# A change to a kernel

A Trainium2 kernel in raw Bass. Each change is traced through the code before it is run; then its result is given, and at the end why.

## The inputs

From the reference program:

~~~python
kernel_name = 'mk_xattn_seq_d2_seqx_r4_9b0c7c'
~~~

The reference program's inputs, by name, type and shape:

~~~text
x: float32 [16, 256, 256]
ctx_1024: float32 [16, 77, 256]
mask_BxS_ff1: float32 [16, 256]
L0_xattn_sa_wq: float32 [256, 256]
L0_xattn_sa_wk: float32 [256, 256]
L0_xattn_sa_wv: float32 [256, 256]
L0_xattn_sa_wo: float32 [256, 256]
L0_xattn_ca_wq: float32 [256, 256]
L0_xattn_ca_wk: float32 [256, 256]
L0_xattn_ca_wv: float32 [256, 256]
L0_xattn_ca_wo: float32 [256, 256]
L0_xattn_ff_w1: float32 [1024, 256]
L0_xattn_ff_b1: float32 [1024]
L0_xattn_ff_w2: float32 [256, 1024]
L0_xattn_ff_b2: float32 [256]
L0_xattn_ln1_g: float32 [256]
L0_xattn_ln1_b: float32 [256]
L0_xattn_ln2_g: float32 [256]
L0_xattn_ln2_b: float32 [256]
L0_xattn_ln3_g: float32 [256]
L0_xattn_ln3_b: float32 [256]
L1_xattn_Wq: float32 [256, 256]
L1_xattn_bq: float32 [256]
L1_xattn_Wk: float32 [256, 256]
L1_xattn_bk: float32 [256]
L1_xattn_Wv: float32 [256, 256]
L1_xattn_bv: float32 [256]
L1_xattn_Wg: float32 [512, 256]
L1_xattn_bg: float32 [256]
~~~

## The kernel

This version passes the check below. Parts that the changes do not touch are left out, as marked.

~~~python
from contextlib import ExitStack
import concourse.bass as bass
from concourse import mybir
F32 = mybir.dt.float32
F32R = mybir.dt.float32r
BF16 = mybir.dt.bfloat16
I32 = mybir.dt.int32
ACT = mybir.ActivationFunctionType
ALU = mybir.AluOpType
AX = mybir.AxisListType
P = 128
B = 16
# ... lines 13 to 37 left out
def atleast(eng, s, v):
    if not (isinstance(v, int) and v <= 0):
        eng.wait_ge(s, v)
# ... lines 41 to 53 left out
def placed(nc, ctx, t, name, shape, ty):
    t.place[name] = -(-nc.sbuf_base // 32) * 32
# ... lines 56 to 62 left out
def context_products(nc, ctx, sem, t, a, sw, d):
# ... lines 64 to 83 left out
    at = lambda n, s, ty, place: nc.alloc_sbuf_tensor_at("x_" + n, s, ty, offset=t.place[place])
    vs = [at(f"vs{i}", [P, H, 2 * DH], F32, place) for i, place in enumerate(("raw_ca_wq", "raw_ca_wo"))]
    vv = [at(f"vv{i}", [P, 2, 2 * D], F32R, place) for i, place in enumerate(("ca_wq0", "ca_wo0"))]
# ... lines 87 to 335 left out
def causal_cross_feed_gated(nc, ctx, sem, t, wq, wk, wv, wo, x_dram, xT_dram, b1, b2, ln1, ln2, ln3, d, w1_dram, w2_dram, out):
# ... lines 337 to 340 left out
    U, V, VS = 12, 8, 6
    NU = U * B
# ... lines 343 to 368 left out
    pair = [ps(f"pair{i}", 1024) for i in range(2)]
    stps, avps = [v[:, 0:512] for v in pair], [v[:, 512:1024] for v in pair]
    misc = ps("misc", 1024)
    bank0, bank1 = misc[:, 0:512], misc[:, 512:1024]
    at = lambda n, s, ty, place, off=0: nc.alloc_sbuf_tensor_at("c_" + n, s, ty, offset=t.place[place] + off)
    half = H * S
    z1, z2 = (at(n, [P, QT, D], F32, x) for n, x in (("z1", "x0"), ("z2", "x1")))
    skx = [v[:].rearrange("p h s -> p (h s)")[:, 0:H * SC].rearrange("p (h s) -> p h s", h=H) for v in sk]
    vc = [v[0:SC, 0] for v in vpad]
    cxh, cxl = at("xh", [P, KT, S], F32R, "a_xh0"), at("xl", [P, KT, S], F32R, "a_xl0")
    fxh = [at("fxh0", [P, KT, S], F32R, "a_xh1"), at("fxh1", [P, KT, S], F32R, "a_pT4")]
    fxl = [at("fxl0", [P, KT, S], F32R, "a_xl1"), at("fxl1", [P, KT, S], F32R, "a_pT5")]
    cparts = [at(f"parts{i}", [P, 3, KT, S], BF16, f"a_parts{i}") for i in range(2)]
    crest = at("rest", [P, KT, S], F32, "a_rest")
    cq, co = t.next_split
    raw_w = [at(f"raw{i}", [P, 2, 512], F32, f"a_sk{i}", half) for i in range(NSTK)]
    hidden_rows = [at(f"hidden{i}", [P, 4, S], F32R, f"a_sk{i}", half) for i in range(NSTK)]
    hh = lambda m: hidden_rows[m // 4][:, m % 4, :]
    hl = lambda m: hidden_rows[2 + m // 4][:, m % 4, :]
    w1_at = [["swq0", "swq1", "swk0", "swk1"], ["swv0", "swv1", "raw_ca_wq", "raw_ca_wo"]]
    w2_at = [[(f"a_vpad{p}", half // 2) for p in range(4)], [("a_parts0", 6 * S * KT), ("a_parts1", 6 * S * KT), ("a_rest", 4 * S * KT), ("a_tr1", 0)]]
    w1_parts = [[at(f"w1_{a}{p}", [P, 512], F32R, w1_at[a][p]) for p in range(4)] for a in range(2)]
    w2_parts = [[at(f"w2_{a}{p}", [P, 512], F32R, *w2_at[a][p]) for p in range(4)] for a in range(2)]
    w1 = lambda a, kt, m: w1_parts[a][2 * kt + m // 4][:, m % 4 * P:(m % 4 + 1) * P]
    w2 = lambda a, m: w2_parts[a][m // 2][:, m % 2 * D:(m % 2 + 1) * D]
    pieces = [(raw_w[p // 2][:, p % 2], p // 2, w1_parts[0][p][:], w1_parts[1][p][:]) for p in range(4)]
    pieces += [(raw_w[2 + p // 2][:, p % 2], 2 + p // 2, w2_parts[0][p][:], w2_parts[1][p][:]) for p in range(4)]
    hid = [at(f"hid{i}", [P, S], F32, "a_o1", 4 * S * i) for i in range(2)] + [at("hid2", [P, S], F32, "a_on1")]
    s_ps, st_ps, av_ps, hy, qm, down = sps[0], stps[0], avps[0], bank0, bank1, sps[1]
    up = [stps[1], avps[1]]
    gsb = lambda n, s, ty: ctx.enter_context(nc.sbuf_tensor("g_" + n, s, ty))
    gat = lambda n, s, ty, place, off=0: nc.alloc_sbuf_tensor_at("g_" + n, s, ty, offset=t.place[place] + off)
    quarter, row_bytes = 4 * KT * S, -(-8 * SCE // 32) * 32
    gvv = [gat(f"vv{i}", [SCE, 2, 2 * D], F32R, *p) for i, p in enumerate((("a_sq0", 0), ("a_sq0", half), ("a_sq1", 0)))]
    wqg = gat("wqg", [P, 2, KT, D], F32R, "a_sq1", half)
    gxh = [gat(f"xh{i}", [P, KT, S], F32R, *p) for i, p in enumerate((("a_sq2", 0), ("a_sq2", 2 * quarter), ("a_sq3", 0)))]
    gxl = [gat(f"xl{i}", [P, KT, S], F32R, *p) for i, p in enumerate((("a_sq2", quarter), ("a_sq2", 3 * quarter), ("a_sq3", quarter)))]
    gate = [gat(f"gate{i}", [P, QT, D], F32, "a_sq3", (2 + i) * quarter) for i in range(2)]
    gz = [gat(f"z{i}", [P, QT, D], F32, "a_sk0", i * quarter) for i in range(2)]
    fold = [gat(f"fold{i}", [P, 2, KT, SCE], F32R, "a_sk1", i * 8 * KT * SCE) for i in range(ND)]
    gated = [gat(f"gated{i}", [P, QT, D], F32, "a_sk2", i * quarter) for i in range(2)]
    fin = [gat(f"fin{i}", [P, QT, D], F32, "a_sk3", i * quarter) for i in range(2)]
    cb = [gat(f"cb{i}", [2, SCE], F32R, "a_xh0", i * row_bytes) for i in range(ND)]
    pth, ptl = (gat(n, [SCE, QT, P], F32R, "a_xl0", i * 4 * QT * P) for i, n in enumerate(("pth", "ptl")))
    p_sb = [gat(f"p{i}", [P, QT, SCE], F32, "a_parts0", i * row_bytes) for i in range(2)]
    onef, one = gat("onef", [2, P], F32, "a_rest", 0), gat("one", [2, P], F32R, "a_rest", 4 * P)
    nmr, half_mask = gsb("nmr", [P, NT], F32), gsb("half_mask", [P, NT], F32)
    nmax, sums, rec = (gsb(n, [P, QT], F32) for n in ("nmax", "sums", "rec"))
    sc, pt = sps[0], bank1
    turned_rows = lambda c: bank1 if c < LONE_H else bank0
    xo = lambda c: pair[0] if c < LONE_XO else pair[(c - LONE_XO + 1) % 2]
    stacks_dead = lambda eng, i: eng.wait_ge(c_st, V * (B - NSTK + i + 1))
    x_loaded = [sem("x_loaded") for _ in range(2)]
    res_loaded = [sem("res_loaded") for _ in range(2)]
    stacked = [sem("stacked") for _ in range(NSTK)]
    shifted = [sem("shift_rows") for _ in range(2)]
    raw_loaded = sem("a_next_weights")
    nm_made, sk_ones, v_ones = sem("a_max_zeroed"), sem("a_stack_ones"), sem("a_value_ones")
    names = ("xh", "xl", "qk", "p1", "r1", "p2", "p3", "v", "vev", "score", "max", "mt", "mh", "ml", "scoreT", "exp", "sel",
             "av", "tr", "rc", "on", "nt", "oh", "ol", "y", "res", "stat", "agg", "wh", "wl", "root")
    (s_xh, s_xl, s_qk, s_p1, s_r1, s_p2, s_p3, s_v, s_vev, s_s, s_max, s_mt, s_mh, s_ml, s_st, s_exp, s_sel, s_av, s_tr, s_rc,
     s_on, s_nt, s_oh, s_ol, s_y, s_res, s_stat, s_agg, s_wh, s_wl, s_root) = (sem("a_" + n) for n in names)
    c_loaded = [sem("feed_weights") for _ in range(4)]
    c_stacked = [sem("c_stacked") for _ in range(NSTK)]
    c_shifted = [sem("c_shift_rows") for _ in range(2)]
    c_wh, c_wl = sem("c_weight_high"), sem("c_weight_low")
    names = ("z", "zr", "h", "ht", "xh", "xl", "q", "p1", "r1", "p2", "p3", "score", "max", "mt", "mh", "ml", "scoreT", "exp",
             "av", "tr", "rc", "on", "nt", "oh", "ol", "y", "res", "stat", "agg", "dev", "z2", "z2r", "h2", "ht2",
             "kept", "fxh", "fxl", "up", "hh", "hid", "hl", "down", "fres", "fstat", "fagg", "rest_dev", "fdev")
    (c_z, c_zr, c_h, c_ht, c_xh, c_xl, c_q, c_p1, c_r1, c_p2, c_p3, c_s, c_max, c_mt, c_mh, c_ml, c_st, c_exp, c_av, c_tr,
     c_rc, c_on, c_nt, c_oh, c_ol, c_y, c_res, c_stat, c_agg, c_dev, c_z2, c_z2r, c_h2, c_ht2,
     c_kept, c_fxh, c_fxl, c_up, c_hh, c_hid, c_hl, c_down, c_fres, c_fstat, c_fagg, c_rest_dev, c_fdev) = (sem("c_" + n) for n in names)
    g_wqg, g_row = sem("g_weights"), sem("g_row")
    g_fold, g_value = [sem("g_fold") for _ in range(ND)], [sem("g_values") for _ in range(ND)]
    stored = [sem("out_stored") for _ in range(2)]
    names = ("nmr", "half", "onef", "one", "pad", "z", "zg", "h", "ht", "xh", "xl", "sc", "max", "exp", "rec", "p", "pt", "pth", "ptl",
             "gates", "xo", "fact", "gated", "fin")
    (g_nmr, g_half, g_onef, g_one, g_pad, g_z, g_zg, g_h, g_ht, g_xh, g_xl, g_sc, g_max, g_exp, g_rec, g_p, g_pt, g_pth, g_ptl,
     g_gates, g_xo, g_fact, g_gated, g_fin) = (sem("g_" + n) for n in names)
    real = lambda b: 0 <= b < B
# ... lines 449 to 461 stand in the diff
        for v in range(V):
            order.append((CROSS, m, v))
            order += steps[v * len(steps) // V:(v + 1) * len(steps) // V]
    order += [(GATED, e, k) for e in range(11, B + 3) for k in range(GV)]
    def score_unit(u):
        if u < 4:
            return 0, range(4 * u, 4 * u + 4), P
        return 1, range(2 * (u - 4), 2 * (u - 4) + 2), S
    def turned_unit(u):
        r, i = divmod(u, 3)
        if i < 2:
            return 0, range(4 * r + 2 * i, 4 * r + 2 * i + 2), 0
        return 1, range(4 * r, 4 * r + 4), P
    def out_slot(c):
        return (c + 3, 4) if c == B - 1 else (c + 3, 10)
    outs_before, q_before, m_before = {}, {}, {}
    outs = qs = ms = 0
    for stage, n, s in order:
        if stage == CAUSAL and real(n - 3) and (n, s) == out_slot(n - 3):
            q_before[n - 3], m_before[n - 3] = qs, ms
            outs += 1
        if stage == CROSS and s == 0 and real(n + 2):
            outs_before["q", n + 2] = outs
            qs += 1
        if stage == CROSS and s == 6 and real(n):
            outs_before["m", n] = outs
            ms += 1
    with nc.Block() as block:
        @block.sync
        def _(sp):
            def load_x(c):
                atleast(sp, s_xl, c - 1)
                sp.dma_start(x[c % 2][:], xT_dram[c].rearrange("(k p) s -> p k s", p=P)).then_inc(x_loaded[c % 2], 16)
            def load_stacks(c):
                sp.wait_ge(s_p3, c + 1)
                atleast(sp, s_st, U * (c - NSTK + 1))
                q, k, done = sq[c % NSTK], sk[c % NSTK], stacked[c % NSTK]
                src = parts[c % 2]
                row = 0
                for term, n in ((0, 3), (1, 2), (2, 1)):
                    for i in range(n):
                        sp.dma_start(q[row + i:row + n * DH:n].rearrange("r h s -> r (h s)"),
                                     src[:, 0, term].rearrange("p k s -> p (k s)")).then_inc(done, 16)
                        sp.dma_start(k[row + i:row + n * DH:n].rearrange("r h s -> r (h s)"),
                                     src[:, 1, i].rearrange("p k s -> p (k s)")).then_inc(done, 16)
                    row += n * DH
            def load_keys(c):
                if c < NSTK:
                    sp.wait_ge(s_st, U * (B - NSTK + c + 1))
                atleast(sp, c_st, V * (c - NSTK + 1))
                row = 0
                for n in (3, 2, 1):
                    for term in range(n):
                        sp.dma_start(skx[c % NSTK][row + term:row + n * DH:n].rearrange("r h s -> r (h s)"),
                                     d.kc[:, term, c].rearrange("(d e) x -> d e x", d=DH)).then_inc(c_stacked[c % NSTK], 16)
                    row += n * DH
            def load_values(c):
                if c < NSTK:
                    sp.wait_ge(s_av, 4 * (B - NSTK + c + 1))
                atleast(sp, c_av, 4 * (c - NSTK + 1))
                sp.dma_start(vc[c % NSTK].rearrange("p h c -> p (h c)"), d.vc[c * SC:(c + 1) * SC]).then_inc(c_stacked[c % NSTK], 16)
            def load_feed_weights(i):
                rows = slice(i * P, (i + 1) * P) if i < KT else slice((i - KT) * 4 * P, (i - KT + 1) * 4 * P)
                src = (w1_dram if i < KT else w2_dram)[rows].rearrange("(k p) c -> p k c", p=P)
                sp.dma_start(raw_w[i][:].rearrange("p a b -> p (a b)").rearrange("p (k c) -> p k c", k=src.shape[1]), src).then_inc(c_loaded[i], 16)
            def load_queries(c):
                sp.wait_ge(c_p3, c + 1)
                row = 0
                for term, n in ((0, 3), (1, 2), (2, 1)):
                    for i in range(n):
                        sp.dma_start(sq[c % NSTK][row + i:row + n * DH:n].rearrange("r h s -> r (h s)"),
                                     cparts[c % 2][:, term].rearrange("p k s -> p (k s)")).then_inc(c_stacked[c % NSTK], 16)
                    row += n * DH
            for n in range(-2, B):
                if real(n + 4):
                    load_x(n + 4)
                if real(n + 2):
                    load_stacks(n + 2)
                    if n == 4:
                        for v in (*t.vv_stored, *t.vs_stored):
                            sp.wait_ge(v, 16 * (t.value_tiles // 2))
                        for w, src in t.next_weights:
                            sp.dma_start(w[:], src).then_inc(raw_loaded, 16)
                    sp.dma_start(t.res[:, QT * (n + 2):QT * (n + 2) + QT, :], x_dram[n + 2]).then_inc(res_loaded[n % 2], 16)
            for c in range(B):
                if c < NSTK:
                    load_keys(c)
                    load_values(c)
                if c >= NSTK:
                    load_keys(c)
                    load_values(c)
                load_queries(c)
                if c < NSTK:
                    load_feed_weights(c)
            def load_gated(c):
                if c == 0:
                    stacks_dead(sp, 1)
                    sp.wait_ge(c_q, B)
                if c >= ND:
                    sp.wait_ge(g_sc, c - ND + 1)
                sp.dma_start(f32(fold[c % ND][:].rearrange("p x k s -> p (x k s)")), d.fold[:, c]).then_inc(g_fold[c % ND], 16)
                sp.dma_start(f32(cb[c % ND][:]), d.cb[0, c * 2 * SCE:(c + 1) * 2 * SCE].rearrange("(x s) -> x s", x=2)).then_inc(g_fold[c % ND], 16)
                if c >= ND:
                    sp.wait_ge(g_xo, c - ND + 1)
                sp.dma_start(f32(gvv[c % ND][0:SC].rearrange("p x c -> p (x c)")), d.vv[c * SC:(c + 1) * SC]).then_inc(g_value[c % ND], 16)
            def store(c):
                sp.wait_ge(g_fin, c + 1)
                sp.dma_start(out[c], fin[c % 2][:]).then_inc(stored[c % 2], 16)
            for c in range(ND):
                load_gated(c)
                sp.dma_start(f32(gvv[c][SC:SCE].rearrange("p x c -> p (x c)")), d.row).then_inc(g_row, 16)
            sp.dma_start(f32(wqg[:].rearrange("p x k c -> p (x k c)")), d.wqg).then_inc(g_wqg, 16)
            for c in range(B):
                if c + ND < B:
                    load_gated(c + ND)
                store(c)
            for v in stored:
                sp.wait_ge(v, 16 * (B // 2))
        @block.tensor
        def _(pe):
            mt = nc.tensor.matmul
            def scores(g):
                c, u = divmod(g, U)
                if not real(c):
                    return
                qt, heads, w = score_unit(u)
                if u == 0:
                    pe.wait_ge(stacked[c % NSTK], 16 * 12 * (c // NSTK + 1))
                atleast(pe, s_max, g - 1)
                out = sps[g % 2]
                diag = out[:].rearrange("p (h k) -> p h k", h=len(heads))[:, :, w - P:w]
                mt(diag, t.identb[:], t.maskb[:, 0:len(heads), :], start=True, stop=False, skip_group_check=True)
                for i, h in enumerate(heads):
                    last = mt(out[:, i * w:(i + 1) * w], sq[c % NSTK][0:KS, h, qt * P:(qt + 1) * P], sk[c % NSTK][0:KS, h, 0:w],
                              start=False, stop=True, skip_group_check=True)
                last.then_inc(s_s, 1)
            def turn_max(c):
                if not real(c):
# ... lines 600 to 606 stand in the diff
                if not real(c):
                    return
                kt, heads, q0 = turned_unit(u)
                w = S - q0
                if g == 0:
                    pe.wait_ge(sk_ones, NSTK)
                if u == 0:
                    pe.wait_ge(shifted[c % 2], 16 * (c // 2 + 1))
                atleast(pe, s_exp, g - 1)
                for i, h in enumerate(heads):
                    last = mt(stps[g % 2][:, i * w:(i + 1) * w], sk[c % NSTK][:, h, kt * P:(kt + 1) * P],
                              sq[c % NSTK][:, h, q0:S], start=True, stop=True, skip_group_check=True)
                last.then_inc(s_st, 1)
            def values(rr):
                c, r = divmod(rr, 4)
                if not real(c):
                    return
                j, ro = divmod(r, 2)
                if rr == 0:
                    pe.wait_ge(v_ones, NVP)
                pe.wait_ge(s_sel, 3 * rr + 3)
                if r == 0:
                    pe.wait_ge(s_vev, c + 1)
                if ro == 0:
                    atleast(pe, s_tr, 2 * (c - 1) + j + 1)
                col = ro * S
                for i in range(4):
                    mt(avps[j][32 * i:32 * i + 32, col:col + S], vpad[c % NVP][:, 0, 4 * r + i, :],
                       pT[(3 * rr + i // 2) % NPT][:, i % 2 * S:i % 2 * S + S], start=True, stop=False, skip_group_check=True)
                for i in range(4):
                    last = mt(avps[j][32 * i:32 * i + 32, col + P:col + S], vpad[c % NVP][:, 1, 4 * r + i, :],
                              pT[(3 * rr + 2) % NPT][:, i * P:(i + 1) * P], start=False, stop=True, skip_group_check=True)
                last.then_inc(s_av, 1)
            def project_qk(c, i):
                if not real(c):
                    return
                if i == 0:
                    pe.wait_ge(s_xl, c + 1)
                    atleast(pe, s_vev, c)
                    atleast(pe, s_ml, c - 2)
                    atleast(pe, s_res, c - 5)
                w, ot = divmod(i, 2)
                last = mm3(nc.tensor, misc[:, i * S:(i + 1) * S], lambda a, kt: (wq, wk)[w][a][:, kt, ot * P:(ot + 1) * P],
                           lambda a, kt: (xh, xl)[a][c % 2][:, kt, :], range(KT))
                if i == 3:
                    last.then_inc(s_qk, 1)
            def project_v(c, kt_):
                if not real(c):
                    return
                if kt_ == 0:
                    pe.wait_ge(s_r1, c + 1)
                last = mm3(nc.tensor, bank0[:, kt_ * D:(kt_ + 1) * D], lambda a, kt: (xh, xl)[a][c % 2][:, kt, kt_ * P:(kt_ + 1) * P],
                           lambda a, kt: wv[a][:, kt, :], range(KT))
                if kt_ == 1:
                    last.then_inc(s_v, 1)
            def project_out(c, qt):
                if not real(c):
                    return
                if qt == 0:
                    pe.wait_ge(s_ol, c + 1)
                    pe.wait_ge(s_r1, min(c + 6, B))
                    atleast(pe, s_res, c)
                    atleast(pe, c_r1, q_before[c])
                    atleast(pe, c_ml, m_before[c])
                last = mm3(nc.tensor, bank1[:, qt * D:(qt + 1) * D], lambda a, kt: (oh, ol)[a][:, kt, qt * P:(qt + 1) * P],
                           lambda a, kt: wo[a][:, kt, :], range(KT))
                if qt == 1:
                    last.then_inc(s_y, 1)
            def causal_slot(n, s):
                g = U * n + s
                scores(g)
                for qt in range(QT):
                    if (n, s - qt) == out_slot(n - 3):
                        project_out(n - 3, qt)
                if s == 1:
                    turn_max(n - 1)
                if 3 <= s < 7:
                    project_qk(n + 2, s - 3)
                if s in (9, 10):
                    project_v(n + 2, s - 9)
                scores_turned(g - ST_LAG)
                if (g - AV_LAG) % 3 == 0:
                    values((g - AV_LAG) // 3)
            def turn_h(c):
                if not real(c):
                    return
# ... lines 693 to 699 stand in the diff
                for kt in range(KT):
                    for qt in range(QT):
                        last = nc.tensor.transpose(hy[:, kt * S + qt * P:kt * S + (qt + 1) * P],
                                                   t.res[:, QT * c + qt, kt * P:(kt + 1) * P], t.ident[:])
                last.then_inc(c_ht, 1)
            def turn_h2(c):
                if not real(c):
                    return
                pe.wait_ge(c_h2, c + 1)
                pe.wait_ge(c_xl, min(c + 8, B))
                pe.wait_ge(c_res, min(c + 2, B))
                for kt in range(KT):
                    for qt in range(QT):
                        last = nc.tensor.transpose(hy[:, kt * S + qt * P:kt * S + (qt + 1) * P],
                                                   t.res[:, QT * c + qt, kt * P:(kt + 1) * P], t.ident[:])
                last.then_inc(c_ht2, 1)
            def project_q(c):
                if not real(c):
                    return
                pe.wait_ge(c_xl, c + 1)
                pe.wait_ge(s_res, outs_before["q", c])
                if c == 0:
                    pe.wait_ge(s_r1, B)
                    pe.wait_ge(s_wl, 2)
                atleast(pe, c_ml, c - 2)
                for ot in range(KT):
                    last = mm3(nc.tensor, qm[:, ot * S:(ot + 1) * S], lambda a, kt: cq[a][:, kt, ot * P:(ot + 1) * P],
                               lambda a, kt: (cxh, cxl)[a][:, kt, :], range(KT))
                last.then_inc(c_q, 1)
            def cross_scores(c, u):
                if not real(c) or u >= VS:
                    return
                qt, heads = u // 3, groups[u % 3]
                n = VS * c + u
                if u == 0:
                    pe.wait_ge(c_stacked[c % NSTK], 16 * 13 * (c // NSTK + 1))
                if n == 0:
                    pe.wait_ge(s_max, NU - 1)
                atleast(pe, c_max, n)
                for i, h in enumerate(heads):
                    last = mt(s_ps[:, i * SC:(i + 1) * SC], sq[c % NSTK][0:KS, h, qt * P:(qt + 1) * P],
                              skx[c % NSTK][0:KS, h, :], start=True, stop=True, skip_group_check=True)
                last.then_inc(c_s, 1)
            def cross_turn_max(c):
                if not real(c):
                    return
                pe.wait_ge(s_res, outs_before["m", c])
                pe.wait_ge(c_max, VS * (c + 1))
                pe.wait_ge(c_r1, min(c + 3, B))
                nc.tensor.transpose(qm[:, 0:P], nm[c % 2][:], t.ident[:]).then_inc(c_mt, 1)
            def cross_scores_turned(g):
                c, u = divmod(g, V)
                if not real(c):
                    return
                if g == 0:
                    pe.wait_ge(s_exp, NU - 1)
                if u == 0:
                    pe.wait_ge(c_shifted[c % 2], 16 * (c // 2 + 1))
                atleast(pe, c_exp, g)
                for i in range(2):
                    h = 2 * u + i
                    last = mt(st_ps[0:SC, i * S:(i + 1) * S], skx[c % NSTK][:, h, :], sq[c % NSTK][:, h, :],
                              start=True, stop=True, skip_group_check=True)
                last.then_inc(c_st, 1)
            def cross_values(rr):
                c, r = divmod(rr, 4)
                if not real(c):
                    return
                ro = r % 2
                pe.wait_ge(c_exp, 2 * rr + 2)
                if rr == 0:
                    pe.wait_ge(s_tr, 2 * B - 1)
                if ro == 0:
                    atleast(pe, c_tr, rr // 2)
                for i in range(4):
                    last = mt(av_ps[32 * i:32 * i + 32, ro * S:ro * S + S], vc[c % NSTK][:, 4 * r + i, :],
                              pT[(2 * rr + i // 2) % NPX][0:SC, i % 2 * S:i % 2 * S + S], start=True, stop=True, skip_group_check=True)
                last.then_inc(c_av, 1)
            def cross_project_out(c):
                if not real(c):
# ... lines 780 to 782 left out
                pe.wait_ge(c_xl, min(c + 6, B))
# ... lines 784 to 916 left out
            for stage, n, s in order:
# ... lines 918 to 924 left out
        def _(act):
# ... lines 926 to 952 left out
            def shift_rows(c):
                if not real(c):
                    return
                act.wait_ge(s_ml, c + 1)
                act.dma_start(sq[c % NSTK][KS:KX].rearrange("r h s -> r (h s)"), mT[c % 2][:]).then_inc(shifted[c % 2], 16)
            def exps(g):
                if not real(g // U):
# ... lines 960 to 974 left out
            def causal_slot(n, s):
# ... lines 976 to 979 left out
                exps(U * n + s - EXP_LAG)
# ... lines 981 to 1150 left out
            for stage, n, s in order:
# ... lines 1152 to 1158 left out
        def _(dve):
            def maxes(g):
                c, u = divmod(g, U)
# ... lines 1162 to 1170 left out
            def shift_low(c):
# ... lines 1172 to 1174 left out
                nc.vector.tensor_tensor(mT[c % 2][2 * H:4 * H], bank0[0:2 * H, 0:P], mT[c % 2][0:2 * H], ALU.subtract).then_inc(s_ml, 1)
# ... lines 1176 to 1225 left out
            def causal_slot(n, s):
                if s == 2:
                    shift_low(n - 1)
                maxes(U * n + s)
# ... lines 1230 to 1321 left out
            def cross_x_low(c):
# ... lines 1323 to 1325 left out
                nc.vector.tensor_tensor(cxl[:], two(hy), f32(cxh[:]), ALU.subtract).then_inc(c_xl, 1)
# ... lines 1327 to 1508 left out
            for stage, n, s in order:
# ... lines 1510 to 1516 left out
        def _(pool):
# ... lines 1518 to 1534 left out
            def causal(g):
                c, u = divmod(g, U)
# ... lines 1537 to 1559 left out
            def causal_slot(n, s):
                causal(U * n + s - SEL_LAG)
# ... lines 1562 to 1658 left out
            for stage, n, s in order:
# ... lines 1660 to 1694 left out
def program(nc, a, out):
    with ExitStack() as whole:
# ... lines 1697 to 1699 left out
        t.place = {}
# ... lines 1701 to 1764 left out
~~~

## The check

Each version is built for the chip and then run in the instruction-level simulator with its race detector on. The run must end, and the outputs must be finite and agree with the reference within bounds. A version can fail by a data race, a semaphore race, a deadlock, NaN or inf, wrong values, a read of memory that it has not written, or a refusal by the build. The simulator fills memory that was never written with NaN and refuses most reads of bytes that still belong to an earlier tile.

## Change 1, to the kernel above

~~~diff
--- before.py
+++ after.py
@@ -449,13 +449,17 @@
     two = lambda v: v[:].rearrange("p (k s) -> p k s", k=KT)
     feed_groups = [range(0, 4), range(4, 8), range(8, 12), range(12, 13), range(13, 14), range(14, 15), range(15, 16)]
     group_of = lambda c: next(i for i, r in enumerate(feed_groups) if c in r)
-    beside = {B - 3: [-4], B - 2: [-3], B - 1: [-2], B: [-1], B + 1: [0, 1], B + 2: [2, 3], B + 3: [4, 5]}
+    beside = {B - 4: [-4], B - 3: [-3], B - 2: [-2], B - 1: [-1], B: [0], B + 1: [1], B + 2: [2, 3], B + 3: [4, 5]}
+    late = {B - 3: [0, 3, 6, 9, 11, 11, 11, 11], B + 1: [0, 3, 6, 9, 9, 10, 10, 11]}
     order = []
     for n in range(-3, B + 4):
         cross = [(CROSS, m, v) for m in beside.get(n, ()) for v in range(V)]
         for s in range(U):
             order.append((CAUSAL, n, s))
-            order += cross[s * len(cross) // U:(s + 1) * len(cross) // U]
+            if n in late:
+                order += [x for x, place in zip(cross, late[n]) if place == s]
+            else:
+                order += cross[s * len(cross) // U:(s + 1) * len(cross) // U]
     along = {B: [-3, -2], B + 1: [-1, 0], B + 2: [1, 2], B + 3: [3, 4], B + 4: [5, 6, 7], B + 5: [8, 9, 10]}
     for m in range(6, B + 7):
         steps = [(GATED, e, k) for e in along.get(m, ()) for k in range(GV)]
@@ -600,7 +604,7 @@
                     return
                 pe.wait_ge(s_max, U * (c + 1))
                 pe.wait_ge(s_vev, min(c + 3, B))
-                atleast(pe, c_xl, c - (B - 3))
+                atleast(pe, c_xl, c - (B - 4))
                 nc.tensor.transpose(bank0[:, 0:P], nm[c % 2][:], t.ident[:]).then_inc(s_mt, 1)
             def scores_turned(g):
                 c, u = divmod(g, U)
@@ -693,7 +697,7 @@
                 pe.wait_ge(c_h, c + 1)
                 if c == 0:
                     pe.wait_ge(s_vev, B)
-                pe.wait_ge(s_ml, min(B - 2 + c, B))
+                pe.wait_ge(s_ml, min(B - 3 + c, B))
                 atleast(pe, c_xl, c)
                 atleast(pe, c_res, c - 5)
                 atleast(pe, c_fxl, c - 7)
~~~

### Trace

1. The diff in order.
   - `beside`: cross entries -4 to 1 are respread, one per causal index from B-4 = 12 to B+1 = 17. Entries 2 to 5 keep their places.
   - `late`: explicit places for n = 13 (entry -3) and n = 17 (entry 1), used by the new loop branch. `order` also feeds `outs_before`, `q_before` and `m_before`.
   - `turn_max`: the `c_xl` threshold rises by one (bank0).
   - `turn_h`: the `s_ml` threshold drops by one (bank0, as `hy`).

2. Placement by hand, U = 12, V = 8. With eight entries the default slice gives v0 at s=1, v1 at 2, v2 at 4, v3 at 5, v4 at 7, v5 at 8, v6 at 10 and v7 at 11. Each goes after `(CAUSAL, n, s)` of that s. This holds for n = 12, 14, 15 and 16. At n = 13 v4 to v7 follow s=11. At n = 17 the places are 0, 3, 6, 9, 9, 10, 10, 11, so v5 and v6 follow s=10. Both lists have eight members, so `zip` drops nothing.

3. Can `turn_h(0)` run too early? It waits `s_vev` 16, fed by `project_v(15)` at n = 13, s = 9 and 10. The old threshold `s_ml` 14 needs `turn_max(13)` at n = 14, s = 1, which places `turn_h(0)` in entry -3. That entry is now at n = 13. If its v is 4 or more it follows s=11, after `project_v`. The slot function is left out; `late[B - 3]` fits that need.

4. Do the bank0 thresholds match the shift? `turn_h(0)` waits `s_ml` 13, from `turn_max(12)` at n = 13, s = 1, earlier on PE. `turn_max(13)` at n = 14 waits `c_xl` 13 - 12 = 1, from `turn_h(0)`. `turn_h(1)` at n = 14 waits `s_ml` 14. `turn_max(14)` at n = 15 waits `c_xl` 2; `turn_max(15)` at n = 16 waits 3, from `turn_h(2)` at n = 15. `turn_h(3)` at n = 16 waits `s_ml` 16. The two alternate on bank0 without overlap. `project_qk(15)` at n = 13, s = 3 to 6 precedes the first `turn_h`. This hunk is consistent.

5. Does bank1 survive? `project_out(c, qt)` uses bank1, with qt 0 at s=10 and qt 1 at s=11 of n = c+3; only c = 15 uses s=4 and 5. `last.then_inc(s_y, 1)` fires only `if qt == 1`. `qm` is also bank1, used by `project_q` and `cross_turn_max`.

6. Which counts result? `outs += 1` happens at the qt 0 slot. A cross entry placed between s=10 and s=11 therefore counts an output whose second half PE has not issued. For `project_q`, v0 is at s=1 or s=0, so it never falls there. `q_before[13]` counts entries -2, -1 and 0, all issued by n = 16, s = 1, so that wait can be met.

7. For `cross_turn_max` the marker is `stage == CROSS and s == 6 and real(n)`. Entry 0 is at n = 16, with v6 after s=10. Outputs 0 to 13 have been counted, so `outs_before["m", 0] = 14`. The call waits `pe.wait_ge(s_res, outs_before["m", c])`, thus 14. Per `atleast(pe, s_res, c)` in `project_out(c)`, `s_res` advances one per sequence, so 14 needs the residual of sequence 13, hence `s_y` 14.

8. That `s_y` comes from `project_out(13, 1)` in `(CAUSAL, 16, 11)`, later in PE's own stream. A PE wait ahead of it cannot be overtaken: the Trainium skill on the TensorEngine allows only LDWEIGHTS to be pulled ahead, with MATMULs in program order. PE would wait on work behind its own wait.

9. Did the old order meet this? At n = 17 sixteen entries gave 0's v6 after s=5 and 1's v6 after s=11. At n = 18 entry 2's v6 follows s=5, after the special slot's qt 1 at s=5. No v6 fell between the halves. The new n = 17 list repeats the problem: v6 of entry 1 after s=10, between the halves of `project_out(14)`.

10. The remaining doubt is the left-out slot function: whether `cross_turn_max(n)` is called at v=6. The marker exists to count for that call, and scores occupy v0 to v5 (`u >= VS` returns), so v=6 fits. The counts are otherwise meaningless.

11. Weighing: bank0 is reordered soundly. The bank1 wait at entry 0, v6 depends on a later PE instruction on every schedule. The forecast is a deadlock around n = 16, s = 10, before values or outputs can be judged.

Verdict before the run: it deadlocks (chance of passing: 12 in 100).

### Result

The version deadlocked.

~~~text
DeadlockException: Deadlock detected!
simulate(): machine quiescent with 8 timeline(s) still parked — deadlock:
  Core 0: PE waits for DVE, DVE waits for PE.
  Core 0: PE is stuck at I-4615 (EventSemaphore, just before kernel.py:753): a_res_101 (Sem145) is 13 and must be >= 14. DVE I-12691 (TensorTensor, kernel.py:1209) would add 1, but comes 1 instruction after I-12690, where DVE is stuck; 2 more instructions would add to it.
  Core 0: DVE is stuck at I-12690 (EventSemaphore, just before kernel.py:1209): a_y_100 (Sem144) is 13 and must be >= 14. PE I-4622 (Matmult, kernel.py:61) would add 1, but comes 7 instructions after I-4615, where PE is stuck; 2 more instructions would add to it.
  Core 0: SP is stuck at I-1095 (DMACopy, kernel.py:519): a_scoreT_90 (Sem134) is 183 and must be >= 192. PE I-4625 (Matmult, kernel.py:621) would add 1, but comes 9 instructions after I-4615, where PE is stuck; 8 more instructions would add to it.
  Core 0: PL is stuck at I-15652 (TensorScalarAffineSelect, kernel.py:1546): a_exp_91 (Sem135) is 183 and must be >= 184. ACT I-10254 (Activation, kernel.py:967) would add 1, but comes 3 instructions after I-10250, where ACT is stuck; 8 more instructions would add to it.
  Core 0: ACT is stuck at I-10250 (EventSemaphore, just before kernel.py:1040): c_mt_132 (Sem176) is 0 and must be >= 1. PE I-4616 (Matmult, kernel.py:753) would add 1, but comes 1 instruction after I-4615, where PE is stuck; 15 more instructions would add to it.
~~~

## Why change 1 failed

Another version passed the same check. Against the failing version:

~~~diff
--- before.py
+++ after.py
@@ -450,7 +450,8 @@
     feed_groups = [range(0, 4), range(4, 8), range(8, 12), range(12, 13), range(13, 14), range(14, 15), range(15, 16)]
     group_of = lambda c: next(i for i, r in enumerate(feed_groups) if c in r)
     beside = {B - 4: [-4], B - 3: [-3], B - 2: [-2], B - 1: [-1], B: [0], B + 1: [1], B + 2: [2, 3], B + 3: [4, 5]}
-    late = {B - 3: [0, 3, 6, 9, 11, 11, 11, 11], B + 1: [0, 3, 6, 9, 9, 10, 10, 11]}
+    late = {B - 3: [0, 3, 6, 9, 11, 11, 11, 11], B: [0, 1, 3, 4, 6, 8, 11, 11],
+            B + 1: [0, 3, 6, 9, 9, 9, 11, 11]}
     order = []
     for n in range(-3, B + 4):
         cross = [(CROSS, m, v) for m in beside.get(n, ()) for v in range(V)]
~~~

`project_out(13, qt)` is split: qt 0 in `(CAUSAL, 16, 10)`, qt 1 in `(CAUSAL, 16, 11)`. The order loop does `outs += 1` at the first half, while `last.then_inc(s_y, 1)` comes only `if qt == 1`. The new `B: [0]` with the default spread puts v6 of cross entry 0 after s=10. The marker `stage == CROSS and s == 6 and real(n)` therefore records `outs_before["m", 0]` = 14, counting outputs 0 to 13.

`cross_turn_max(0)` then waits `pe.wait_ge(s_res, outs_before["m", c])` for 14. The message has PE there, with a_res at 13. DVE's next addition to a_res stands behind a wait for a_y 14, whose next addition is PE's I-4622, seven instructions after I-4615. PE waits on work behind its own wait.

The repair's `B: [0, 1, 3, 4, 6, 8, 11, 11]` moves v6 past s=11, so the second half is issued first. The `B + 1` list does the same for entry 1. This cures the order. The deciding rule comes from the code's program order and the message. A chip would likely hang too (not run): the TensorEngine page pulls only LDWEIGHTS ahead and keeps matmuls in program order.

In the kernel before the change no real entry's v6 fell between the halves: entry 0's v6 followed s=5 of n = 17, entry 1's followed s=11.

The trace in hindsight. The forecast was right. Steps 7 and 8 decided it: a wait for 14 whose source is the later qt 1 matmul; the message shows 13 against 14. Two sentences are too wide, though no conclusion rests on the excess. Step 9's "No v6 fell between the halves" holds only for real entries: in the old order the v6 of entries -4 to -1 already followed s=10, but the marker skips them by `real(n)`. Step 6's "v0 is at s=1 or s=0" misses entries 3 and 5, whose v0 follows s=6, which is also outside the halves. Step 10 guessed the left-out slot function's call of `cross_turn_max` at v=6; the message, with `c_mt` at 0 and PE stuck before its transpose, supports that place. Step 3's guess that `turn_h(0)` falls at v=4 or later is supported likewise, since PE passed n = 13; step 4's entry mapping rests on the same left-out function. Step 9's second fault, entry 1's v6 between the halves of `project_out(14)`, was not run, as the machine stopped at entry 0; the passing version no longer has it.

To carry over. When interleaved work is moved and wait thresholds are computed from the order list, check whether the moved item falls between the place where an event is counted and the later instruction on the same engine that signals it.
